# A change to a kernel

A Trainium2 kernel in raw Bass. Each change is traced through the code before it is run; then its result is given, and at the end why.

## The inputs

From the reference program:

~~~python
kernel_name = 'mk_gnn_ffn_d1_gnn_r16_01e7d6'
~~~

The reference program's inputs, by name, type and shape:

~~~text
x: float32 [625, 512]
src: int32 [10625]
dst: int32 [10625]
L0_gnn_eps: float32 []
L0_gnn_W1: float32 [512, 1024]
L0_gnn_b1: float32 [1024]
L0_gnn_g1: float32 [1024]
L0_gnn_be1: float32 [1024]
L0_gnn_W2: float32 [1024, 512]
L0_gnn_b2: float32 [512]
L0_gnn_g2: float32 [512]
L0_gnn_be2: float32 [512]
L0_ffn_Wr: float32 [512, 64]
L0_ffn_sWg: float32 [2, 512, 512]
L0_ffn_sWu: float32 [2, 512, 512]
L0_ffn_sWd: float32 [2, 512, 512]
L0_ffn_Wg: float32 [64, 512, 512]
L0_ffn_Wu: float32 [64, 512, 512]
L0_ffn_Wd: float32 [64, 512, 512]
~~~

## The kernel

This version passes the check below. Parts that the changes do not touch are left out, as marked.

~~~python
import concourse.bass as bass
from concourse import mybir
from contextlib import ExitStack
f32 = mybir.dt.float32
f32r = mybir.dt.float32r
bf16 = mybir.dt.bfloat16
i16 = mybir.dt.int16
i32 = mybir.dt.int32
u32 = mybir.dt.uint32
ALU = mybir.AluOpType
ACT = mybir.ActivationFunctionType
AX = mybir.AxisListType
def gnn_moe_kernel(nc, x_in, src_in, dst_in, eps_in, W1, b1, g1, be1, W2, b2, g2, be2,
                   Wr, sWg, sWu, sWd, Wg, Wu, Wd, out):
    N, D = x_in.shape
    NE = src_in.shape[0]
    H = W1.shape[1]
    E = Wg.shape[0]
    NS = sWg.shape[0]
    TOPK = 6
    EPS = 1e-5
    P = 125
    T = N // P
    C = NE // P
    assert N == T * P and NE == C * P and D == 512 and H == 2 * D and E == 64
    KD = D // 128
    KH = H // 128
    U = 11
    CP = -(-C // U) * U
    HALF = 314
    NP = 2 * HALF
    CAP = 88
    TILES = -(-N // CAP)
    ROWS = TILES * CAP
    DUMMY = N
    TAB = DUMMY + CAP
    MAXOV = 128
    NR = 9
    NSH = NS * T
    ITEM0 = 4 + 3 * NS
    ITEMS = ITEM0 + 3 * E
    ctx = ExitStack()
    with ctx:
        base = [-(-nc.sbuf_base // 64) * 64]
        def region(size):
            at = base[0]
            base[0] = at + -(-size // 64) * 64
            assert base[0] <= nc.sbuf_usable_end, base[0]
            return at
        class Region:
            def __init__(self, size):
                self.start, self.end = region(size), 0
                self.end = base[0]
                self.at = self.start
            def rewind(self):
                self.at = self.start
            def place(self, name, shape, dt):
                n = mybir.dt.size(dt)
                for s in shape[1:]:
                    n *= s
                t = nc.alloc_sbuf_tensor_at(name, shape, dt, offset=self.at)
                self.at += -(-n // 32) * 32
                assert self.at <= self.end, (name, self.at - self.end)
                return t
        rMisc = Region(11136)
        rX = Region(T * D * 4)
        rH0 = Region(T * D * 4)
        rAT = Region(T * N * 4)
        rHT = Region(2 * KD * NP * 4 + 64)
# ... lines 70 to 79 left out
        before = m("before", [P, P], bf16)
# ... lines 81 to 92 left out
        after = m("after", [C, 1], f32)
# ... lines 94 to 105 left out
        vtmp = m("vtmp", [128, T], f32)
        marks = m("marks", [1, T + 2], f32)
        bscale = m("bscale", [128, KH + KD], f32)
        bshift = m("bshift", [128, KH + KD], f32)
        ovrow = m("ovrow", [1, 2 * MAXOV + 1], i32)
        lidx = m("lidx", [CAP, 1], i32)
        gidx = [m(f"gidx{i}", [CAP, 1], i32) for i in range(2)]
        sidx = [m(f"sidx{i}", [CAP, 1], i32) for i in range(2)]
        wr_f = m("wr_f", [128, KD, E], f32)
        wr_hi = m("wr_hi", [128, KD, E], f32r)
        wr_lo = m("wr_lo", [128, KD, E], f32r)
        x_sb = rX.place("x_sb", [P, T, D], f32)
        h0 = rH0.place("h0", [P, T, D], f32)
        rH0.rewind()
# ... lines 120 to 147 left out
        ysb = [rWin.place(f"ysb{i}", [CAP, D], f32) for i in range(2)]
# ... lines 149 to 179 left out
        ocol = rOh.place("ocol", [128, 6], f32)
        idx_sb = rOh.place("idx_sb", [CAP, E], i32)
        gate_sb = rOh.place("gate_sb", [CAP, E], f32)
        lcol = rOh.place("lcol", [CAP, 2], f32)
        iota64 = rOh.place("iota64", [128, E], f32)
        rowoff = rOh.place("rowoff", [128, E], f32)
        rHT.rewind()
        src_i = rHT.place("src_i", [C, P], i32)
        dstf = rHT.place("dstf", [C, P], f32)
        srcf = rHT.place("srcf", [C, P], f32)
        zrows = rHT.place("zrows", [CAP, D], f32)
        dst_i = rHT.place("dst_i", [C, P], i32)
        ps = ctx.enter_context(nc.psum_tensor("ps", [128, 8, 512], f32))
        x_tab = nc.dram_tensor("x_tab", [TAB, D], f32, kind="Internal").ap()
        out_tab = nc.dram_tensor("out_tab", [TAB, D], f32, kind="Internal").ap()
        slots = nc.dram_tensor("slots", [E * ROWS, 2], f32, kind="Internal").ap()
        def sem(name):
            return ctx.enter_context(nc.semaphore(name))
        s_edges, s_x, s_vec, s_eps, s_wr = (sem(n) for n in
                                            ("edges_in", "x_in", "vectors_in", "eps_in", "router_in"))
        s_raw = [sem(f"raw_in{i}") for i in range(NR)]
        s_pre = sem("prefilled")
# ... lines 202 to 219 left out
        s_acc = sem("base_sum")
        s_hi, s_lo = sem("weights_hi"), sem("weights_lo")
        s_g, s_u, s_th, s_d, s_tx = (sem(n) for n in ("gate_product", "up_product", "h_T", "down_product", "x_T"))
        s_silu, s_mul, s_hhi, s_hlo, s_y = (sem(n) for n in ("silu_done", "h_done", "h_hi", "h_lo", "y_ready"))
        s_xg = [sem(f"x_gathered{i}") for i in range(2)]
        s_xhi, s_xlo = sem("x_hi"), sem("x_lo")
        s_col = sem("index_column")
        s_go = sem("indirect_let_through")
        s_tab, s_scat, s_lc, s_li, s_out = (sem(n) for n in (
            "out_tab_base", "y_added", "extra_slots_in", "extra_index", "out_done"))
        W1v = W1.rearrange("(k p) n -> p k n", p=128)
        W2v = W2.rearrange("(k p) n -> p k n", p=128)
        first = [W1v[:, :, 0:512], W1v[:, :, 512:1024], W2v[:, 0:KD, :], W2v[:, KD:KH, :]]
        for s in range(NS):
            first += [w[s].rearrange("(k p) n -> p k n", p=128) for w in (sWg, sWu, sWd)]
        experts = [w.rearrange("e (k p) n -> e p k n", p=128) for w in (Wg, Wu, Wd)]
        G_, U_, D_ = 1, 2, 0
        PAIRS = (E - 2) // 2
        SIX = 6
        ROUNDS = (E - 4) // SIX
        assert 3 * SIX % NR == 0 and SIX % 2 == 0 and ROUNDS * SIX == E - 4
        uses = [len([i for i in range(ITEMS) if i % NR == s]) for s in range(NR)]
        def item_of(r, j):
            return ITEM0 + 3 * j - 1 + r
        def slot_of(r, j):
            return item_of(r, j) % NR
        def count_of(r, j, i=None):
            first_round = 16 * (item_of(r, j) // NR + 1)
            return first_round if i is None else i * (16 * 3 * SIX // NR) + first_round
        block = ctx.enter_context(nc.Block())
        @block.sync
        def _(sp):
            sp.dma_start(dst_i[:], dst_in.rearrange("(c p) -> c p", p=P)).then_inc(s_edges, 16)
            sp.dma_start(src_i[:], src_in.rearrange("(c p) -> c p", p=P)).then_inc(s_edges, 16)
            sp.dma_start(x_sb[:], x_in.rearrange("(t p) d -> p t d", p=P)).then_inc(s_x, 16)
            for i in range(2):
                sp.dma_start(raw[i][:], first[i]).then_inc(s_raw[i], 16)
            sp.wait_ge(s_adj, T)
            for i in range(2, ITEM0):
                if i >= NR:
                    sp.wait_ge(s_lo, i - NR + 1)
                if i == 6:
                    sp.wait_ge(s_z, KH + KD)
                if i == 7:
                    sp.wait_ge(s_acc, 1)
                    sp.wait_ge(s_xtab, 16)
                if i == 8:
                    sp.wait_ge(s_dest, 1)
                sp.dma_start(raw[i % NR][:], first[i]).then_inc(s_raw[i % NR], 16)
            for r, i in ((0, ITEM0), (1, ITEM0 + 1)):
                sp.wait_ge(s_lo, i - NR + 1)
                sp.dma_start(raw[i % NR][:], experts[r][0]).then_inc(s_raw[i % NR], 16)
            def load_step(j, c):
                for r in range(3):
                    slot = slot_of(r, c)
                    sp.wait_ge(s_lo, item_of(r, j) - NR + 1)
                    sp.dma_start(raw[slot][:], experts[r][j if r < 2 else j - 1]).then_inc(s_raw[slot], 16)
            for j in range(1, 4):
                load_step(j, j)
            with sp.Fori(0, ROUNDS) as i:
                for c in range(4, 4 + SIX):
                    load_step(i * SIX + c, c)
            sp.wait_ge(s_lo, ITEMS - NR)
            sp.dma_start(raw[(ITEMS - 1) % NR][:], experts[2][E - 1]).then_inc(s_raw[(ITEMS - 1) % NR], 16)
            sp.wait_ge(s_ov, 1)
            total = sp.value_load(ovrow[0:1, 2 * MAXOV:2 * MAXOV + 1], min_val=0, max_val=MAXOV)
            with sp.If(total > 0):
                with sp.Fori(0, total) as o:
                    e = sp.value_load(ovrow[0:1, bass.ds(o, 1)], min_val=0, max_val=E - 1)
                    sp.wait_ge(s_lo, o * 3 + ITEMS)
                    for r in range(3):
                        sp.dma_start(raw[r][:], experts[r][e]).then_inc(s_raw[r], 16)
            sp.wait_ge(s_scat, total * 16 + 16 * E)
            sp.dma_start(out.rearrange("(a b) d -> a (b d)", b=5), out_tab[0:N, :].rearrange("(a b) d -> a (b d)", b=5)).then_inc(s_out, 16)
            sp.wait_ge(s_out, 16)
        @block.gpsimd
        def _(pool):
            g = nc.gpsimd
            g.iota(iota16[:], pattern=[[1, N]], base=0, channel_multiplier=0).then_inc(s_cst, 1)
            g.memset(ident[:], 0.0).then_inc(s_cst, 1)
            pool.wait_ge(s_cst, 2)
# ... lines 301 to 309 left out
            g.iota(lpre[:, :, 0], pattern=[[0, TILES], [1, CAP]], base=DUMMY, channel_multiplier=0,
                   **imp).then_inc(s_cst, 1)
            g.memset(zrows[:], 0.0).then_inc(s_cst, 1)
            pool.wait_ge(s_cst, 10)
            g.dma_start(slots.rearrange("(e r) v -> e (r v)", r=ROWS),
                        lpre[:].rearrange("e r v -> e (r v)")).then_inc(s_pre, 16)
            g.dma_start(x_tab[DUMMY:TAB, :], zrows[:]).then_inc(s_pre, 16)
            g.dma_start(out_tab[DUMMY:TAB, :], zrows[:]).then_inc(s_pre, 16)
            g.memset(before[:], 1.0).then_inc(s_cst, 1)
            pool.wait_ge(s_cst, 11)
            g.affine_select(out=before[:], in_=before[:], compare_op=ALU.is_gt, fill=0.0, base=0,
                            pattern=[[1, P]], channel_multiplier=-1).then_inc(s_cst, 1)
            g.memset(ones_b[:], 1.0).then_inc(s_cst, 1)
            pool.wait_ge(s_xn, T)
            g.dma_start(x_tab[0:N, :].rearrange("(t p) d -> p t d", p=P), xn[:]).then_inc(s_xtab, 16)
            pool.wait_ge(s_z, KH + KD)
            g.iota(iota64[:], pattern=[[1, E]], base=0, channel_multiplier=0, **imp).then_inc(s_cst, 1)
            g.iota(rowoff[:], pattern=[[ROWS, E]], base=0, channel_multiplier=0, **imp).then_inc(s_cst, 1)
            g.iota(pair[:, :, 0].rearrange("p (k t) -> p k t", t=T), pattern=[[0, TOPK], [P, T]], base=0,
                   channel_multiplier=1, **imp).then_inc(s_cst, 1)
            pool.wait_ge(s_dest, 1)
            pool.wait_ge(s_cst, 16)
            pool.wait_ge(s_pre, 48)
            for n in range(TOPK * T):
                g.indirect_dma_start(out=slots, out_offset=bass.IndirectOffsetOnAxis(ap=dest_i[:, n:n + 1].bitcast(u32), axis=0),
                                     in_=pair[:, n, :], in_offset=None).then_inc(s_sct, 16)
            pool.wait_ge(s_sct, 16 * TOPK * T)
            g.dma_start(ltile[:], slots.rearrange("(e r) v -> e r v", r=ROWS)[:, 0:CAP, :]).then_inc(s_lst, 16)
            pool.wait_ge(s_xtab, 16)
            pool.wait_ge(s_idx, 1)
            def gather(j, h, copies):
                g.tensor_copy(gidx[h][:], idx_sb[:, bass.ds(j, 1)]).then_inc(s_col, 1)
                pool.wait_ge(s_col, copies)
                pool.sem_inc(s_go, 1)
                g.indirect_dma_start(out=xg[h][:], out_offset=None, in_=x_tab,
                                     in_offset=bass.IndirectOffsetOnAxis(ap=gidx[h][:].bitcast(u32), axis=0)
                                     ).then_inc(s_xg[h], 16)
            def scatter(j, h, copies):
                g.tensor_copy(sidx[h][:], idx_sb[:, bass.ds(j, 1)]).then_inc(s_col, 1)
                pool.wait_ge(s_col, copies)
                pool.wait_ge(s_y, j + (NSH + 1))
                if not isinstance(j, int) or j >= 1:
                    pool.wait_ge(s_scat, j * 16)
                pool.sem_inc(s_go, 1)
                g.indirect_dma_start(out=out_tab, out_offset=bass.IndirectOffsetOnAxis(ap=sidx[h][:].bitcast(u32), axis=0),
                                     in_=ysb[h][:], in_offset=None, compute_op=ALU.add).then_inc(s_scat, 16)
            gather(0, 0, 1)
            gather(1, 1, 2)
            pool.wait_ge(s_y, NSH)
            g.dma_start(out_tab[0:N, :].rearrange("(t p) d -> p t d", p=P), x_sb[:]).then_inc(s_tab, 16)
            pool.wait_ge(s_tab, 16)
            pool.wait_ge(s_tx, 1)
            gather(2, 0, 3)
            pool.wait_ge(s_tx, 2)
            gather(3, 1, 4)
            pool.wait_ge(s_tx, 3)
            gather(4, 0, 5)
            scatter(0, 0, 6)
            with pool.Fori(0, (E - 6) // 2) as i:
                for h in range(2):
                    pool.wait_ge(s_tx, i * 2 + (h + 4))
                    gather(i * 2 + (5 + h), 1 - h, i * 4 + (7 + 2 * h))
                    scatter(i * 2 + (1 + h), 1 - h, i * 4 + (8 + 2 * h))
            pool.wait_ge(s_tx, E - 2)
            gather(E - 1, 1, 2 * E - 5)
            for j in range(E - 5, E):
                scatter(j, j % 2, E + j + 1)
            pool.wait_ge(s_scat, 16 * E)
            pool.wait_ge(s_ov, 1)
            total = pool.value_load(ovrow[0:1, 2 * MAXOV:2 * MAXOV + 1], min_val=0, max_val=MAXOV)
            with pool.If(total > 0):
                with pool.Fori(0, total) as o:
                    at = pool.value_load(ovrow[0:1, bass.ds(o + MAXOV, 1)], min_val=0, max_val=E * ROWS - CAP)
                    g.dma_start(lcol[:], slots[bass.ds(at, CAP), :]).then_inc(s_lc, 16)
                    pool.wait_ge(s_li, o + 1)
                    pool.sem_inc(s_go, 1)
                    g.indirect_dma_start(out=xg[0][:], out_offset=None, in_=x_tab,
                                         in_offset=bass.IndirectOffsetOnAxis(ap=lidx[:, 0:1].bitcast(u32), axis=0)
                                         ).then_inc(s_xg[0], 16)
                    pool.wait_ge(s_y, o + (NSH + E + 1))
                    pool.sem_inc(s_go, 1)
                    g.indirect_dma_start(out=out_tab, out_offset=bass.IndirectOffsetOnAxis(ap=lidx[:, 0:1].bitcast(u32), axis=0),
                                         in_=ysb[0][:], in_offset=None, compute_op=ALU.add).then_inc(s_scat, 16)
                    pool.wait_ge(s_scat, o * 16 + 16 * (E + 1))
        @block.scalar
        def _(act):
            sc = nc.scalar
            at = 0
            for v, k in ((b1, KH), (g1, KH), (be1, KH), (b2, KD), (g2, KD), (be2, KD)):
                act.dma_start(vrows[at:at + k, :], v.rearrange("(k p) -> k p", p=128)).then_inc(s_vec, 16)
# ... lines 400 to 404 left out
            def split_hi(slot, use, buf):
                act.wait_ge(s_raw[slot], use)
                sc.activation(wt_hi[buf][:], raw[slot][:], ACT.Copy).then_inc(s_hi, 1)
            def a_copy(b):
                act.wait_ge(s_adj, b + 1)
                if b == 0:
                    act.wait_ge(s_pre, 48)
                else:
                    act.wait_ge(s_aT, b)
                q = 2 * (b % 2)
                sc.activation(ablk[:, 0:4 * P], ps[0:P, q, 0:4 * P], ACT.Copy).then_inc(s_ac, 1)
                sc.activation(ablk[:, 4 * P:N], ps[0:P, q + 1, 0:P], ACT.Copy).then_inc(s_ac, 1)
            def at_copy(b):
                act.wait_ge(s_aT, b + 1)
                if b >= 2:
                    act.wait_ge(s_agg, b - 1)
                sc.activation(aT[b % 2][:, 0:4, :], ps[0:P, 4, 0:4 * P].rearrange("p (s n) -> p s n", s=4),
                              ACT.Copy).then_inc(s_atc, 1)
                sc.activation(aT[b % 2][:, 4, :], ps[0:P, 7, 0:P], ACT.Copy).then_inc(s_atc, 1)
            def agg_hi(b):
                act.wait_ge(s_agg, b + 1)
                sc.activation(hT_hi[:, :, b * P:(b + 1) * P],
                              ps[:, 5, 0:KD * P].rearrange("p (k n) -> p k n", k=KD), ACT.Copy).then_inc(s_hhiT, 1)
# ... lines 428 to 442 left out
            def z_copy(i, dst, bias):
                act.wait_ge(s_z, i + 1)
                q = 2 * (i % 2)
                sc.activation(dst.rearrange("p (h n) -> p h n", h=2), ps[:, q:q + 2, 0:HALF], ACT.Identity,
                              bias=vcols[:, bias:bias + 1]).then_inc(s_zc, 1)
# ... lines 448 to 493 left out
            def silu(J, h, m_):
                act.wait_ge(s_g, J + 1)
                if not isinstance(J, int) or J >= 2:
                    act.wait_ge(s_th, J - 1)
                sc.activation(hs[h][0:m_, :], ps[0:m_, 0, :], ACT.Silu).then_inc(s_silu, 1)
            def h_hi(J, m_):
                act.wait_ge(s_th, J + 1)
                if not isinstance(J, int) or J >= 1:
                    act.wait_ge(s_d, J)
                sc.activation(hTj_hi[:, :, 0:m_], ps[:, 3, 0:KD * m_].rearrange("p (k n) -> p k n", k=KD),
                              ACT.Copy).then_inc(s_hhi, 1)
# ... lines 505 to 521 left out
            def x_hi(j, h):
                act.wait_ge(s_tx, j + 1)
                if not isinstance(j, int) or j >= 2:
                    act.wait_ge(s_u, j + (NSH - 1))
                sc.activation(xT_hi[h][:], ps[:, 5, 0:KD * CAP].rearrange("p (k n) -> p k n", k=KD),
                              ACT.Copy).then_inc(s_xhi, 1)
            def y_copy(j, h, gate):
                act.wait_ge(s_d, j + (NSH + 1))
                if not isinstance(j, int) or j >= 2:
                    act.wait_ge(s_scat, j * 16 - 16)
                sc.activation(ysb[h][:], ps[0:CAP, 2, :], ACT.Copy, scale=gate).then_inc(s_y, 1)
            x_hi(0, 0)
            h_hi(NSH - 1, P)
            def step(j, c, i=None):
                J = j + NSH
                h = c % 2
                silu(J, h, CAP)
                if c > 0:
                    h_hi(J - 1, CAP)
                if c < E - 1:
                    x_hi(j + 1, 1 - h)
                    split_hi(slot_of(0, c + 1), count_of(0, c + 1, i), G_)
                    act.wait_ge(s_u, J + 1)
                    split_hi(slot_of(1, c + 1), count_of(1, c + 1, i), U_)
                    act.wait_ge(s_d, J)
                    split_hi(slot_of(2, c + 1), count_of(2, c + 1, i), D_)
                else:
                    act.wait_ge(s_d, J)
                    split_hi((ITEMS - 1) % NR, 16 * uses[(ITEMS - 1) % NR], D_)
                if c > 0:
                    y_copy(j - 1, 1 - h, gate_sb[:, bass.ds(j - 1, 1)])
            for j in range(3):
                step(j, j)
            with act.Fori(0, ROUNDS) as i:
                for c in range(3, 3 + SIX):
                    step(i * SIX + c, c, i)
            step(E - 1, E - 1)
            h_hi(NSH + E - 1, CAP)
            y_copy(E - 1, 1, gate_sb[:, E - 1:E])
            act.wait_ge(s_ov, 1)
            total = act.value_load(ovrow[0:1, 2 * MAXOV:2 * MAXOV + 1], min_val=0, max_val=MAXOV)
            with act.If(total > 0):
                with act.Fori(0, total) as o:
                    for r, buf in enumerate((G_, U_, D_)):
                        act.wait_ge(s_raw[r], o * 16 + 16 * (uses[r] + 1))
                        act.wait_ge(s_d, o + (NSH + E))
                        sc.activation(wt_hi[buf][:], raw[r][:], ACT.Copy).then_inc(s_hi, 1)
                    x_hi(o + E, 0)
                    silu(o + (NSH + E), 0, CAP)
                    h_hi(o + (NSH + E), CAP)
                    act.wait_ge(s_scat, o * 16 + 16 * E)
                    y_copy(o + E, 0, lcol[:, 1:2])
        @block.vector
        def _(dve):
            v = nc.vector
            n_v = [0]
            def link(ins):
                n_v[0] += 1
                ins.then_inc(s_v, 1)
                dve.wait_ge(s_v, n_v[0])
# ... lines 582 to 595 left out
            link(v.tensor_scalar(after[:], pidx[0:C, :], 1.0, None, ALU.add))
            v.tensor_scalar(bounds[:, 0:T], touch[:], fromend[:], None, ALU.mult).then_inc(s_bnd, 1)
            v.tensor_scalar(bounds[:, T:2 * T], touch[:], after[:], None, ALU.mult).then_inc(s_bnd, 1)
            dve.wait_ge(s_edgeT, 1)
            v.tensor_copy(dcol[:, 0:C], ps[0:P, 6, 0:C])
            link(v.tensor_copy(scol[:, 0:C], ps[0:P, 6, C:2 * C]))
            def sources(a, b):
                for c in range(a, b):
                    v.tensor_scalar(oh[:, c, :], iota16[0:P, :], scol[:, c:c + 1], None, ALU.is_equal).then_inc(s_oh, 1)
            FIRST = 2
            sources(0, 9)
            dve.wait_ge(s_bndT, 1)
            v.tensor_reduce(bmax[:], ps[0:2 * T, 7, 0:C], axis=AX.X, op=ALU.max).then_inc(s_bmx, 1)
            sources(9, FIRST * U)
            dve.wait_ge(s_bmxT, 1)
# ... lines 611 to 629 left out
            def more_sources(b):
                made = FIRST if b == 0 else dve.value_load(brow_i[0:1, 2 * T + b - 1:2 * T + b],
                                                           min_val=FIRST, max_val=CP // U)
                want = dve.value_load(brow_i[0:1, 2 * T + b:2 * T + b + 1], min_val=FIRST, max_val=CP // U)
                with dve.If(want > made):
                    with dve.Fori(0, want - made) as i:
                        for u in range(U):
                            c = nc.s_assert_within((i + made) * U + u, u, CP - U + u,
                                                   skip_runtime_bounds_check_because="groups made <= CP / U")
                            v.tensor_scalar(oh[:, bass.ds(c, 1), :].rearrange("p a n -> p (a n)"), iota16[0:P, :],
                                            scol[:, bass.ds(c, 1)], None, ALU.is_equal).then_inc(s_oh, 1)
            def windows(b):
                lo = dve.value_load(brow_i[0:1, b:b + 1], min_val=0, max_val=C - 1)
                n = dve.value_load(brow_i[0:1, T + b:T + b + 1], min_val=1, max_val=CP // U)
                if b >= 1:
                    dve.wait_ge(s_adj, b)
                with dve.Fori(0, n) as i:
                    c = nc.s_assert_within(lo + i * U, 0, CP - U,
                                           skip_runtime_bounds_check_because="lo + U n <= CP")
                    v.tensor_tensor(win[:, bass.ds(i * U, U), :],
                                    iota16[0:P, b * P:(b + 1) * P].unsqueeze(1).broadcast_to([P, U, P]),
                                    dcol[:, bass.ds(c, U)].unsqueeze(2).broadcast_to([P, U, P]),
                                    ALU.is_equal).then_inc(s_win, 1)
            def newton(n, m_):
                link(v.reciprocal(rstd[0:m_, 0:n], vroot[0:m_, 0:n]))
                link(v.tensor_tensor(vtmp[0:m_, 0:n], rstd[0:m_, 0:n], rstd[0:m_, 0:n], ALU.mult))
                link(v.tensor_tensor(vtmp[0:m_, 0:n], vtmp[0:m_, 0:n], veps[0:m_, 0:n], ALU.mult))
                link(v.tensor_scalar(vtmp[0:m_, 0:n], vtmp[0:m_, 0:n], -0.5, 1.5, ALU.mult, ALU.add))
                link(v.tensor_tensor(rstd[0:m_, 0:n], rstd[0:m_, 0:n], vtmp[0:m_, 0:n], ALU.mult))
            def layernorm(dst, src, roots, done):
# ... lines 660 to 664 left out
                link(v.memset(marks[:, T:T + 1], 0.0))
                v.tensor_scalar(veps[0:P, :], mv[0:P, :, 1], EPS, None, ALU.add).then_inc(s_var, 1)
                dve.wait_ge(s_root, roots)
                newton(T, P)
# ... lines 669 to 684 left out
            def at_diag(b):
                dve.wait_ge(s_atc, 2 * b + 2)
                sl = aT[b % 2][:, b, :]
                v.scalar_tensor_tensor(sl, ident[0:P, 0:P], eps1[:], sl, ALU.mult, ALU.add).then_inc(s_at, 1)
            def agg_lo(b):
                dve.wait_ge(s_hhiT, b + 1)
                v.tensor_tensor(hT_lo[:, :, b * P:(b + 1) * P],
                                ps[:, 5, 0:KD * P].rearrange("p (k n) -> p k n", k=KD),
                                hT_hi[:, :, b * P:(b + 1) * P].bitcast(f32), ALU.subtract).then_inc(s_hT, 1)
            def split_lo(slot, i, buf):
                dve.wait_ge(s_hi, i + 2)
                v.tensor_tensor(wt_lo[buf][:], raw[slot][:], wt_hi[buf][:].bitcast(f32),
                                ALU.subtract).then_inc(s_lo, 1)
            dve.wait_ge(s_pre, 48)
            v.memset(hT_hi[:, :, N:NP].bitcast(f32), 0.0)
            v.memset(hT_lo[:, :, N:NP].bitcast(f32), 0.0)
            for b in range(2, T):
                if b >= 3:
                    more_sources(b)
                    windows(b)
                at_diag(b - 2)
                if b >= 3:
                    agg_lo(b - 3)
            v.tensor_tensor(x_sb[:], x_sb[:], h0[:], ALU.add).then_inc(s_v, 1)
            n_v[0] += 1
            at_diag(T - 2)
# ... lines 711 to 717 left out
            def bn_stats_of(z, i):
                dve.wait_ge(s_zc, i + 1)
                v.bn_stats(st6[:, 0, :], z[:, 0:HALF])
                link(v.bn_stats(st6[:, 1, :], z[:, HALF:N]))
                link(v.bn_aggr(mv[:, 0, :], st6[:, 0:2, :].rearrange("p a b -> p (a b)")))
                v.tensor_scalar(veps[:, 0:1], mv[:, 0, 1:2], EPS, None, ALU.add).then_inc(s_var, 1)
            def bn_scale(i, gam, bet):
                dve.wait_ge(s_root, i + 2)
                newton(1, 128)
                link(v.tensor_tensor(bscale[:, i:i + 1], rstd[:, 0:1], vcols[:, gam:gam + 1], ALU.mult))
                link(v.tensor_tensor(vtmp[:, 0:1], mv[:, 0, 0:1], bscale[:, i:i + 1], ALU.mult))
                v.tensor_tensor(bshift[:, i:i + 1], vcols[:, bet:bet + 1], vtmp[:, 0:1], ALU.subtract).then_inc(s_sc, 1)
# ... lines 730 to 740 left out
            def x1_piece(d):
                q = 4 + 2 * (d % 2)
                dve.wait_ge(s_h2T, d + 1)
                v.tensor_tensor(x_sb[:, 0:4, d * 128:(d + 1) * 128], x_sb[:, 0:4, d * 128:(d + 1) * 128],
                                ps[0:P, q, :].rearrange("p (t n) -> p t n", t=4), ALU.add)
                v.tensor_tensor(x_sb[:, 4, d * 128:(d + 1) * 128], x_sb[:, 4, d * 128:(d + 1) * 128],
                                ps[0:P, q + 1, 0:128], ALU.add).then_inc(s_x1, 1)
            bn_stats_of(z2[:, 0, :], KH)
            for d in range(KD):
# ... lines 750 to 787 left out
            def route_mask():
                dve.wait_ge(s_cst, 16)
                link(v.tensor_tensor(ohk[:], iota64[0:P, :].unsqueeze(1).unsqueeze(1).broadcast_to([P, TOPK, T, E]),
                                     top8f[:, :, 0:TOPK].rearrange("p t k -> p k t").unsqueeze(3)
                                     .broadcast_to([P, TOPK, T, E]), ALU.is_equal))
                with nc.allow_low_precision(reason="sums of zeros and at most a single one"):
                    v.tensor_reduce(maskb[:], ohk[:].rearrange("p k t e -> p t e k"), axis=AX.X,
                                    op=ALU.add).then_inc(s_mask, 1)
            def route_dest():
                dve.wait_ge(s_pos, 1)
                link(v.tensor_tensor(slotv[:], ps[0:P, 6, 0:T * E].rearrange("p (t e) -> p t e", t=T),
                                     rowoff[0:P, :].unsqueeze(1).broadcast_to([P, T, E]), ALU.add))
                for k in range(TOPK):
                    v.tensor_tensor(prod[:, k, :, :], ohk[:, k, :, :], slotv[:], ALU.mult)
                link(v.memset(marks[:, T:T + 1], 0.0))
                link(v.tensor_reduce(dest[:], prod[:], axis=AX.X, op=ALU.add))
                v.tensor_copy(dest_i[:], dest[:].rearrange("p k t -> p (k t)")).then_inc(s_dest, 1)
# ... lines 805 to 820 left out
            def route_rows():
                dve.wait_ge(s_ovT, 1)
                v.tensor_copy(ovrow[:, 0:2 * MAXOV], ps[0:1, 4, 0:2 * MAXOV])
                link(v.tensor_copy(ovrow[:, 2 * MAXOV:2 * MAXOV + 1], incl[0:1, E - 1:E]))
                v.memset(marks[:, T + 1:T + 2], 0.0).then_inc(s_ov, 1)
            def route_index():
                dve.wait_ge(s_lstT, 1)
                link(v.tensor_copy(gate_sb[:], ps[0:CAP, 4, E:2 * E]))
                v.tensor_copy(idx_sb[:], ps[0:CAP, 4, 0:E]).then_inc(s_idx, 1)
            def mult(J, h, m_):
                dve.wait_ge(s_silu, J + 1)
                dve.wait_ge(s_u, J + 1)
                v.tensor_tensor(hs[h][0:m_, :], hs[h][0:m_, :], ps[0:m_, 1, :], ALU.mult).then_inc(s_mul, 1)
            def h_lo(J, m_):
                dve.wait_ge(s_hhi, J + 1)
                v.tensor_tensor(hTj_lo[:, :, 0:m_], ps[:, 3, 0:KD * m_].rearrange("p (k n) -> p k n", k=KD),
                                hTj_hi[:, :, 0:m_].bitcast(f32), ALU.subtract).then_inc(s_hlo, 1)
            def y_add(q):
                dve.wait_ge(s_d, q + 1)
                if q == 0:
                    dve.wait_ge(s_acc, 1)
                if q >= T:
                    dve.wait_ge(s_y, q - T + 1)
                v.tensor_tensor(x_sb[:, q % T, :], x_sb[:, q % T, :], ps[0:P, 2, :], ALU.add).then_inc(s_y, 1)
            plan = {0: route_top, 1: route_mask, 2: route_dest, 3: route_extra, 5: route_rows, 8: route_index}
            for q in range(NSH):
# ... lines 847 to 861 left out
            def x_lo(j, h):
                dve.wait_ge(s_xhi, j + 1)
                v.tensor_tensor(xT_lo[h][:], ps[:, 5, 0:KD * CAP].rearrange("p (k n) -> p k n", k=KD),
                                xT_hi[h][:].bitcast(f32), ALU.subtract).then_inc(s_xlo, 1)
# ... lines 866 to 869 left out
            def step(j, c):
                J = j + NSH
                h = c % 2
                if c > 0:
                    h_lo(J - 1, CAP)
                if c < E - 1:
                    x_lo(j + 1, 1 - h)
                    split_lo(slot_of(0, c + 1), item_of(0, j + 1), G_)
                    mult(J, h, CAP)
                    split_lo(slot_of(1, c + 1), item_of(1, j + 1), U_)
                    split_lo(slot_of(2, c + 1), item_of(2, j + 1), D_)
                else:
                    mult(J, h, CAP)
                    split_lo((ITEMS - 1) % NR, ITEMS - 1, D_)
# ... lines 884 to 888 left out
            step(E - 1, E - 1)
            h_lo(NSH + E - 1, CAP)
            total = dve.value_load(ovrow[0:1, 2 * MAXOV:2 * MAXOV + 1], min_val=0, max_val=MAXOV)
            with dve.If(total > 0):
                with dve.Fori(0, total) as o:
                    dve.wait_ge(s_lc, o * 16 + 16)
                    dve.wait_ge(s_scat, o * 16 + 16 * E)
                    v.tensor_copy(lidx[:], lcol[:, 0:1]).then_inc(s_li, 1)
                    for r, buf in enumerate((G_, U_, D_)):
                        split_lo(r, o * 3 + (ITEMS + r), buf)
                    x_lo(o + E, 0)
                    mult(o + (NSH + E), 0, CAP)
                    h_lo(o + (NSH + E), CAP)
        @block.tensor
        def _(pe):
            t_ = nc.tensor
            pe.wait_ge(s_cst, 3)
            pe.wait_ge(s_edgef, 2)
            t_.transpose(ps[0:P, 6, 0:C], dstf[:], ident[0:C, 0:C])
            t_.transpose(ps[0:P, 6, C:2 * C], srcf[:], ident[0:C, 0:C]).then_inc(s_edgeT, 1)
# ... lines 909 to 912 left out
            NV = 3 * (KH + KD)
# ... lines 914 to 943 left out
            def a_transpose(b):
                pe.wait_ge(s_ac, 2 * b + 2)
                if b >= 1:
                    pe.wait_ge(s_atc, 2 * b)
                for s in range(T):
                    o = ps[0:P, 4, s * P:(s + 1) * P] if s < 4 else ps[0:P, 7, 0:P]
                    last = t_.transpose(o, ablk[:, s * P:(s + 1) * P], ident[0:P, 0:P])
                last.then_inc(s_aT, 1)
            def aggregate(b):
                pe.wait_ge(s_at, b + 1)
                pe.wait_ge(s_h0, T)
                if b >= 1:
                    pe.wait_ge(s_hT, b)
                for d in range(KD):
                    for s in range(T):
                        last = t_.matmul(ps[:, 5, d * P:(d + 1) * P], h0[:, s, d * 128:(d + 1) * 128],
                                         aT[b % 2][:, s, :], start=(s == 0), stop=(s == T - 1))
                last.then_inc(s_agg, 1)
# ... lines 962 to 970 left out
            def split_product(outs, terms, relu=False):
                n = len(terms)
                for k, (ah, al, bh, bl) in enumerate(terms):
                    if relu:
                        pe.wait_ge(s_rlo, k + 1)
                        if k == KD:
                            pe.wait_ge(s_lo, 4)
                    for p_, (a, b) in enumerate(((ah, bh), (ah, bl), (al, bh))):
                        for o, r in zip(outs, b):
                            last = t_.matmul(o, a, r, start=(k == 0 and p_ == 0), stop=(k == n - 1 and p_ == 2))
                return last
            def halves(t, k):
                return [t[:, k, 0:HALF], t[:, k, HALF:NP]]
# ... lines 984 to 995 left out
            def h2_transpose(d):
                q = 4 + 2 * (d % 2)
                pe.wait_ge(s_r, KH + d + 1)
                if d >= 2:
                    pe.wait_ge(s_x1, d - 1)
                for t in range(T):
                    last = t_.transpose(ps[0:P, q + t // 4, (t % 4) * 128:(t % 4 + 1) * 128],
                                        z2[:, d, t * P:(t + 1) * P], ident[:])
                last.then_inc(s_h2T, 1)
# ... lines 1005 to 1038 left out
            def product(bank, m_, lhi, llo, buf, done):
                split_product([ps[0:m_, bank, :]],
                              [(lhi(k), llo(k), [wt_hi[buf][:, k, :]], [wt_lo[buf][:, k, :]])
                               for k in range(KD)]).then_inc(done, 1)
            def gate(J, m_, lhi, llo):
                if not isinstance(J, int) or J >= 1:
                    pe.wait_ge(s_silu, J)
                product(0, m_, lhi, llo, G_, s_g)
            def up(J, m_, lhi, llo):
                if not isinstance(J, int) or J >= 1:
                    pe.wait_ge(s_mul, J)
                product(1, m_, lhi, llo, U_, s_u)
            def h_transpose(J, h, m_):
                pe.wait_ge(s_mul, J + 1)
                if not isinstance(J, int) or J >= 1:
                    pe.wait_ge(s_hlo, J)
                for k in range(KD):
                    last = t_.transpose(ps[:, 3, k * m_:(k + 1) * m_], hs[h][0:m_, k * 128:(k + 1) * 128],
                                        ident[0:m_, 0:m_])
                last.then_inc(s_th, 1)
            def down(J, m_):
                pe.wait_ge(s_hlo, J + 1)
                if not isinstance(J, int) or J >= 1:
                    pe.wait_ge(s_y, J)
                product(2, m_, lambda k: hTj_hi[:, k, 0:m_], lambda k: hTj_lo[:, k, 0:m_], D_, s_d)
            def positions():
                pe.wait_ge(s_mask, 1)
                for t in range(T):
                    for s in range(t + 1):
                        last = t_.matmul(ps[0:P, 6, t * E:(t + 1) * E], before[:] if s == t else ones_b[:, 0:P],
                                         maskb[:, s, :], start=(s == 0), stop=(s == t))
                for s in range(T):
                    last = t_.matmul(ps[:, 7, 0:E], ones_b[:], maskb[:, s, :], start=(s == 0), stop=(s == T - 1))
                last.then_inc(s_pos, 1)
            def extra_rows():
                pe.wait_ge(s_ovc, 1)
                pe.wait_ge(s_exp, T)
                for r in range(2):
                    last = t_.transpose(ps[0:1, 4, r * MAXOV:(r + 1) * MAXOV], ocol[:, r:r + 1], ident[:])
                last.then_inc(s_ovT, 1)
            def list_columns():
                pe.wait_ge(s_lst, 16)
                pe.wait_ge(s_ov, 1)
                for r in range(2):
                    last = t_.transpose(ps[0:CAP, 4, r * E:(r + 1) * E], ltile[:, :, r], ident[0:E, 0:E])
                last.then_inc(s_lstT, 1)
            def x_transpose(j, h, use):
                pe.wait_ge(s_xg[h], use)
                if not isinstance(j, int) or j >= 1:
                    pe.wait_ge(s_xlo, j)
                for k in range(KD):
                    last = t_.transpose(ps[:, 5, k * CAP:(k + 1) * CAP], xg[h][:, k * 128:(k + 1) * 128],
                                        ident[0:CAP, 0:CAP])
                last.then_inc(s_tx, 1)
# ... lines 1093 to 1123 left out
            def step(j, h, hn, xuse, first_=False, last_=False):
                J = j + NSH
                i = item_of(0, j)
                if first_:
                    pe.wait_ge(s_lo, ITEM0 + 1)
                else:
                    pe.wait_ge(s_lo, i + 1)
                if first_:
                    pe.wait_ge(s_xlo, 1)
                else:
                    pe.wait_ge(s_xlo, j + 1)
                lhi = lambda k: xT_hi[h][:, k, :]
                llo = lambda k: xT_lo[h][:, k, :]
                gate(J, CAP, lhi, llo)
                if not first_:
                    h_transpose(J - 1, hn, CAP)
                if not last_:
                    x_transpose(j + 1, hn, xuse)
                if first_:
                    pe.wait_ge(s_lo, ITEM0 + 2)
                else:
                    pe.wait_ge(s_lo, i + 2)
                up(J, CAP, lhi, llo)
                if not first_:
                    pe.wait_ge(s_lo, i + 3)
                    down(J - 1, CAP)
# ... lines 1150 to 1169 left out
_INS = ['x', 'src', 'dst', 'L0_gnn_eps', 'L0_gnn_W1', 'L0_gnn_b1', 'L0_gnn_g1', 'L0_gnn_be1', 'L0_gnn_W2',
        'L0_gnn_b2', 'L0_gnn_g2', 'L0_gnn_be2', 'L0_ffn_Wr', 'L0_ffn_sWg', 'L0_ffn_sWu', 'L0_ffn_sWd',
        'L0_ffn_Wg', 'L0_ffn_Wu', 'L0_ffn_Wd']
def kernel(**inputs):
# ... lines 1174 to 1179 left out
    for name in _INS:
# ... lines 1181 to 1184 left out
        args.append(nc.dram_tensor(f"in_{name}", a.shape, _mybir.dt.from_np(a.dtype), kind="ExternalInput").ap())
    n, d = inputs['x'].shape
    args.append(nc.dram_tensor("out_0", (n, d), _mybir.dt.float32, kind="ExternalOutput").ap())
# ... lines 1188 to 1191 left out
~~~

## The check

Each version is built for the chip and then run in the instruction-level simulator with its race detector on. The run must end, and the outputs must be finite and agree with the reference within bounds. A version can fail by a data race, a semaphore race, a deadlock, NaN or inf, wrong values, a read of memory that it has not written, or a refusal by the build. The simulator fills memory that was never written with NaN and refuses most reads of bytes that still belong to an earlier tile.

## Change 1, to the kernel above

~~~diff
--- before.py
+++ after.py
@@ -37,6 +37,7 @@
     MAXOV = 128
     NR = 9
     NSH = NS * T
+    PRE = 6 * 16
     ITEM0 = 4 + 3 * NS
     ITEMS = ITEM0 + 3 * E
     ctx = ExitStack()
@@ -109,8 +110,6 @@
         bshift = m("bshift", [128, KH + KD], f32)
         ovrow = m("ovrow", [1, 2 * MAXOV + 1], i32)
         lidx = m("lidx", [CAP, 1], i32)
-        gidx = [m(f"gidx{i}", [CAP, 1], i32) for i in range(2)]
-        sidx = [m(f"sidx{i}", [CAP, 1], i32) for i in range(2)]
         wr_f = m("wr_f", [128, KD, E], f32)
         wr_hi = m("wr_hi", [128, KD, E], f32r)
         wr_lo = m("wr_lo", [128, KD, E], f32r)
@@ -183,15 +182,18 @@
         lcol = rOh.place("lcol", [CAP, 2], f32)
         iota64 = rOh.place("iota64", [128, E], f32)
         rowoff = rOh.place("rowoff", [128, E], f32)
+        rH0.rewind()
+        rAT.rewind()
+        sums = [rH0.place("sum0", [P, T, D], f32), rAT.place("sum1", [P, T, D], f32)]
         rHT.rewind()
         src_i = rHT.place("src_i", [C, P], i32)
         dstf = rHT.place("dstf", [C, P], f32)
         srcf = rHT.place("srcf", [C, P], f32)
-        zrows = rHT.place("zrows", [CAP, D], f32)
+        zrows = rHT.place("zrows", [P, D], f32)
         dst_i = rHT.place("dst_i", [C, P], i32)
         ps = ctx.enter_context(nc.psum_tensor("ps", [128, 8, 512], f32))
         x_tab = nc.dram_tensor("x_tab", [TAB, D], f32, kind="Internal").ap()
-        out_tab = nc.dram_tensor("out_tab", [TAB, D], f32, kind="Internal").ap()
+        out_tab = [nc.dram_tensor(f"out_tab{i}", [TAB, D], f32, kind="Internal").ap() for i in range(2)]
         slots = nc.dram_tensor("slots", [E * ROWS, 2], f32, kind="Internal").ap()
         def sem(name):
             return ctx.enter_context(nc.semaphore(name))
@@ -223,10 +225,11 @@
         s_silu, s_mul, s_hhi, s_hlo, s_y = (sem(n) for n in ("silu_done", "h_done", "h_hi", "h_lo", "y_ready"))
         s_xg = [sem(f"x_gathered{i}") for i in range(2)]
         s_xhi, s_xlo = sem("x_hi"), sem("x_lo")
-        s_col = sem("index_column")
         s_go = sem("indirect_let_through")
-        s_tab, s_scat, s_lc, s_li, s_out = (sem(n) for n in (
-            "out_tab_base", "y_added", "extra_slots_in", "extra_index", "out_done"))
+        s_scat = [sem(f"y_added{i}") for i in range(2)]
+        s_sum = [sem(f"sums_in{i}") for i in range(2)]
+        s_fin0, s_fin, s_lc, s_li, s_out = (sem(n) for n in (
+            "out_tile_half", "out_tile", "extra_slots_in", "extra_index", "out_done"))
         W1v = W1.rearrange("(k p) n -> p k n", p=128)
         W2v = W2.rearrange("(k p) n -> p k n", p=128)
         first = [W1v[:, :, 0:512], W1v[:, :, 512:1024], W2v[:, 0:KD, :], W2v[:, KD:KH, :]]
@@ -289,9 +292,14 @@
                     sp.wait_ge(s_lo, o * 3 + ITEMS)
                     for r in range(3):
                         sp.dma_start(raw[r][:], experts[r][e]).then_inc(s_raw[r], 16)
-            sp.wait_ge(s_scat, total * 16 + 16 * E)
-            sp.dma_start(out.rearrange("(a b) d -> a (b d)", b=5), out_tab[0:N, :].rearrange("(a b) d -> a (b d)", b=5)).then_inc(s_out, 16)
-            sp.wait_ge(s_out, 16)
+            sp.wait_ge(s_scat[1], 8 * E)
+            sp.wait_ge(s_scat[0], total * 16 + 8 * E)
+            sp.dma_start(sums[0][:], out_tab[0][0:N, :].rearrange("(t p) d -> p t d", p=P)).then_inc(s_sum[0], 16)
+            sp.dma_start(sums[1][:], out_tab[1][0:N, :].rearrange("(t p) d -> p t d", p=P)).then_inc(s_sum[1], 16)
+            for t in range(T):
+                sp.wait_ge(s_fin, t + 1)
+                sp.dma_start(out[t * P:(t + 1) * P, :], x_sb[:, t, :]).then_inc(s_out, 16)
+            sp.wait_ge(s_out, 16 * T)
         @block.gpsimd
         def _(pool):
             g = nc.gpsimd
@@ -313,8 +321,11 @@
             pool.wait_ge(s_cst, 10)
             g.dma_start(slots.rearrange("(e r) v -> e (r v)", r=ROWS),
                         lpre[:].rearrange("e r v -> e (r v)")).then_inc(s_pre, 16)
-            g.dma_start(x_tab[DUMMY:TAB, :], zrows[:]).then_inc(s_pre, 16)
-            g.dma_start(out_tab[DUMMY:TAB, :], zrows[:]).then_inc(s_pre, 16)
+            g.dma_start(x_tab[DUMMY:TAB, :], zrows[0:CAP, :]).then_inc(s_pre, 16)
+            for tab in out_tab:
+                g.dma_start(tab[0:N, :].rearrange("(t p) d -> p t d", p=P),
+                            zrows[:].unsqueeze(1).broadcast_to([P, T, D])).then_inc(s_pre, 16)
+                g.dma_start(tab[DUMMY:TAB, :], zrows[0:CAP, :]).then_inc(s_pre, 16)
             g.memset(before[:], 1.0).then_inc(s_cst, 1)
             pool.wait_ge(s_cst, 11)
             g.affine_select(out=before[:], in_=before[:], compare_op=ALU.is_gt, fill=0.0, base=0,
@@ -329,7 +340,7 @@
                    channel_multiplier=1, **imp).then_inc(s_cst, 1)
             pool.wait_ge(s_dest, 1)
             pool.wait_ge(s_cst, 16)
-            pool.wait_ge(s_pre, 48)
+            pool.wait_ge(s_pre, PRE)
             for n in range(TOPK * T):
                 g.indirect_dma_start(out=slots, out_offset=bass.IndirectOffsetOnAxis(ap=dest_i[:, n:n + 1].bitcast(u32), axis=0),
                                      in_=pair[:, n, :], in_offset=None).then_inc(s_sct, 16)
@@ -337,44 +348,29 @@
             g.dma_start(ltile[:], slots.rearrange("(e r) v -> e r v", r=ROWS)[:, 0:CAP, :]).then_inc(s_lst, 16)
             pool.wait_ge(s_xtab, 16)
             pool.wait_ge(s_idx, 1)
-            def gather(j, h, copies):
-                g.tensor_copy(gidx[h][:], idx_sb[:, bass.ds(j, 1)]).then_inc(s_col, 1)
-                pool.wait_ge(s_col, copies)
+            def gather(j):
+                h = j % 2
+                if j >= 2:
+                    pool.wait_ge(s_tx, j - 1)
                 pool.sem_inc(s_go, 1)
                 g.indirect_dma_start(out=xg[h][:], out_offset=None, in_=x_tab,
-                                     in_offset=bass.IndirectOffsetOnAxis(ap=gidx[h][:].bitcast(u32), axis=0)
+                                     in_offset=bass.IndirectOffsetOnAxis(ap=idx_sb[:, j:j + 1].bitcast(u32), axis=0)
                                      ).then_inc(s_xg[h], 16)
-            def scatter(j, h, copies):
-                g.tensor_copy(sidx[h][:], idx_sb[:, bass.ds(j, 1)]).then_inc(s_col, 1)
-                pool.wait_ge(s_col, copies)
+            def scatter(j):
+                h = j % 2
                 pool.wait_ge(s_y, j + (NSH + 1))
-                if not isinstance(j, int) or j >= 1:
-                    pool.wait_ge(s_scat, j * 16)
+                if j >= 2:
+                    pool.wait_ge(s_scat[h], j // 2 * 16)
                 pool.sem_inc(s_go, 1)
-                g.indirect_dma_start(out=out_tab, out_offset=bass.IndirectOffsetOnAxis(ap=sidx[h][:].bitcast(u32), axis=0),
-                                     in_=ysb[h][:], in_offset=None, compute_op=ALU.add).then_inc(s_scat, 16)
-            gather(0, 0, 1)
-            gather(1, 1, 2)
-            pool.wait_ge(s_y, NSH)
-            g.dma_start(out_tab[0:N, :].rearrange("(t p) d -> p t d", p=P), x_sb[:]).then_inc(s_tab, 16)
-            pool.wait_ge(s_tab, 16)
-            pool.wait_ge(s_tx, 1)
-            gather(2, 0, 3)
-            pool.wait_ge(s_tx, 2)
-            gather(3, 1, 4)
-            pool.wait_ge(s_tx, 3)
-            gather(4, 0, 5)
-            scatter(0, 0, 6)
-            with pool.Fori(0, (E - 6) // 2) as i:
-                for h in range(2):
-                    pool.wait_ge(s_tx, i * 2 + (h + 4))
-                    gather(i * 2 + (5 + h), 1 - h, i * 4 + (7 + 2 * h))
-                    scatter(i * 2 + (1 + h), 1 - h, i * 4 + (8 + 2 * h))
-            pool.wait_ge(s_tx, E - 2)
-            gather(E - 1, 1, 2 * E - 5)
-            for j in range(E - 5, E):
-                scatter(j, j % 2, E + j + 1)
-            pool.wait_ge(s_scat, 16 * E)
+                g.indirect_dma_start(out=out_tab[h], out_offset=bass.IndirectOffsetOnAxis(ap=idx_sb[:, j:j + 1].bitcast(u32), axis=0),
+                                     in_=ysb[h][:], in_offset=None, compute_op=ALU.add).then_inc(s_scat[h], 16)
+            for j in range(E + 4):
+                if j < E:
+                    gather(j)
+                if j >= 4:
+                    scatter(j - 4)
+            pool.wait_ge(s_scat[0], 8 * E)
+            pool.wait_ge(s_scat[1], 8 * E)
             pool.wait_ge(s_ov, 1)
             total = pool.value_load(ovrow[0:1, 2 * MAXOV:2 * MAXOV + 1], min_val=0, max_val=MAXOV)
             with pool.If(total > 0):
@@ -388,9 +384,9 @@
                                          ).then_inc(s_xg[0], 16)
                     pool.wait_ge(s_y, o + (NSH + E + 1))
                     pool.sem_inc(s_go, 1)
-                    g.indirect_dma_start(out=out_tab, out_offset=bass.IndirectOffsetOnAxis(ap=lidx[:, 0:1].bitcast(u32), axis=0),
-                                         in_=ysb[0][:], in_offset=None, compute_op=ALU.add).then_inc(s_scat, 16)
-                    pool.wait_ge(s_scat, o * 16 + 16 * (E + 1))
+                    g.indirect_dma_start(out=out_tab[0], out_offset=bass.IndirectOffsetOnAxis(ap=lidx[:, 0:1].bitcast(u32), axis=0),
+                                         in_=ysb[0][:], in_offset=None, compute_op=ALU.add).then_inc(s_scat[0], 16)
+                    pool.wait_ge(s_scat[0], o * 16 + 8 * E + 16)
         @block.scalar
         def _(act):
             sc = nc.scalar
@@ -408,7 +404,7 @@
             def a_copy(b):
                 act.wait_ge(s_adj, b + 1)
                 if b == 0:
-                    act.wait_ge(s_pre, 48)
+                    act.wait_ge(s_pre, PRE)
                 else:
                     act.wait_ge(s_aT, b)
                 q = 2 * (b % 2)
@@ -525,10 +521,10 @@
                     act.wait_ge(s_u, j + (NSH - 1))
                 sc.activation(xT_hi[h][:], ps[:, 5, 0:KD * CAP].rearrange("p (k n) -> p k n", k=KD),
                               ACT.Copy).then_inc(s_xhi, 1)
-            def y_copy(j, h, gate):
+            def y_copy(j, h, gate, before):
                 act.wait_ge(s_d, j + (NSH + 1))
-                if not isinstance(j, int) or j >= 2:
-                    act.wait_ge(s_scat, j * 16 - 16)
+                if not isinstance(before, int) or before >= 1:
+                    act.wait_ge(s_scat[h], before * 16)
                 sc.activation(ysb[h][:], ps[0:CAP, 2, :], ACT.Copy, scale=gate).then_inc(s_y, 1)
             x_hi(0, 0)
             h_hi(NSH - 1, P)
@@ -549,7 +545,8 @@
                     act.wait_ge(s_d, J)
                     split_hi((ITEMS - 1) % NR, 16 * uses[(ITEMS - 1) % NR], D_)
                 if c > 0:
-                    y_copy(j - 1, 1 - h, gate_sb[:, bass.ds(j - 1, 1)])
+                    y_copy(j - 1, 1 - h, gate_sb[:, bass.ds(j - 1, 1)],
+                           (c - 1) // 2 if i is None else i * (SIX // 2) + (c - 1) // 2)
             for j in range(3):
                 step(j, j)
             with act.Fori(0, ROUNDS) as i:
@@ -557,7 +554,7 @@
                     step(i * SIX + c, c, i)
             step(E - 1, E - 1)
             h_hi(NSH + E - 1, CAP)
-            y_copy(E - 1, 1, gate_sb[:, E - 1:E])
+            y_copy(E - 1, 1, gate_sb[:, E - 1:E], (E - 1) // 2)
             act.wait_ge(s_ov, 1)
             total = act.value_load(ovrow[0:1, 2 * MAXOV:2 * MAXOV + 1], min_val=0, max_val=MAXOV)
             with act.If(total > 0):
@@ -569,8 +566,7 @@
                     x_hi(o + E, 0)
                     silu(o + (NSH + E), 0, CAP)
                     h_hi(o + (NSH + E), CAP)
-                    act.wait_ge(s_scat, o * 16 + 16 * E)
-                    y_copy(o + E, 0, lcol[:, 1:2])
+                    y_copy(o + E, 0, lcol[:, 1:2], o + E // 2)
         @block.vector
         def _(dve):
             v = nc.vector
@@ -695,7 +691,7 @@
                 dve.wait_ge(s_hi, i + 2)
                 v.tensor_tensor(wt_lo[buf][:], raw[slot][:], wt_hi[buf][:].bitcast(f32),
                                 ALU.subtract).then_inc(s_lo, 1)
-            dve.wait_ge(s_pre, 48)
+            dve.wait_ge(s_pre, PRE)
             v.memset(hT_hi[:, :, N:NP].bitcast(f32), 0.0)
             v.memset(hT_lo[:, :, N:NP].bitcast(f32), 0.0)
             for b in range(2, T):
@@ -892,13 +888,20 @@
             with dve.If(total > 0):
                 with dve.Fori(0, total) as o:
                     dve.wait_ge(s_lc, o * 16 + 16)
-                    dve.wait_ge(s_scat, o * 16 + 16 * E)
+                    dve.wait_ge(s_scat[0], o * 16 + 8 * E)
                     v.tensor_copy(lidx[:], lcol[:, 0:1]).then_inc(s_li, 1)
                     for r, buf in enumerate((G_, U_, D_)):
                         split_lo(r, o * 3 + (ITEMS + r), buf)
                     x_lo(o + E, 0)
                     mult(o + (NSH + E), 0, CAP)
                     h_lo(o + (NSH + E), CAP)
+            dve.wait_ge(s_sum[0], 16)
+            for t in range(T):
+                v.tensor_tensor(x_sb[:, t, :], x_sb[:, t, :], sums[0][:, t, :], ALU.add).then_inc(s_fin0, 1)
+            dve.wait_ge(s_sum[1], 16)
+            for t in range(T):
+                dve.wait_ge(s_fin0, t + 1)
+                v.tensor_tensor(x_sb[:, t, :], x_sb[:, t, :], sums[1][:, t, :], ALU.add).then_inc(s_fin, 1)
         @block.tensor
         def _(pe):
             t_ = nc.tensor
~~~

### Trace

1. The hunks in diff order.
- New constant `PRE = 96`.
- `gidx`/`sidx` go away.
- `sums[0]` is placed in rH0 and `sums[1]` in rAT, each [125,5,512] f32. `zrows` grows from 88 to 125 partitions.
- `out_tab` becomes two DRAM tables.
- Semaphores: `s_col` and `s_tab` leave; `s_scat[2]`, `s_sum[2]`, `s_fin0`, `s_fin` arrive.
- SP tail: loads both tables, then stores `out` per tile from `x_sb`.
- Pool: zero fills of both tables; waits on `s_pre` become `PRE`.
- Pool: gather/scatter unrolled, with index columns read straight from `idx_sb`. The base store of `x_sb` is removed.
- Overflow scatter goes to table 0.
- ACT: `a_copy` wait, and `y_copy(j, h, gate, before)`.
- DVE: `PRE` wait, `lidx` wait, ten final adds.

2. `s_pre` count. Increments: slots 16, x_tab dummy 16, then two per table for two tables, 64. The total is 96 = `6 * 16`. The printed waiters (`a_copy(0)`, DVE before the `hT_hi` memset, Pool before the slot scatters) all use `PRE`. Pool issues all six after `s_cst` 10 with no further wait between, so no cycle forms.

3. Could `zrows` be overwritten while its fills still read it? It shares rHT with `hT_hi`/`hT_lo`. Those are written by ACT `agg_hi`, after `a_copy(0)` waited for 96, and by DVE after its own wait for 96. Per-partition bytes stay 2048, so `dst_i` keeps its offset. `g.memset(zrows[:], 0.0)` covers all 125 partitions before `s_cst` 10. The fill source has a zero step; the Trainium skill's DMA page says a source may repeat, while a destination must name each element once. Here the destination covers rows t*125+p once each. Fills are complete before the first `scatter`.

4. Placement. `sums` need 5*512*4 = 10240 bytes. rH0 is 10240; rAT is 5*625*4 = 12500. Both fit, and no region grows. Semaphores grow by a net three.

5. Gathers. j=0 and j=1 go without a tx wait, one per buffer. j=2 waits `s_tx` 1, so the transpose of expert 0 has left `xg[0]`. j=33 waits 32, covering expert 31 of `xg[1]`. j=63 waits 62, covering expert 61. The old numbers match: `gather(2,...)` after 1, last after `E - 2`. Index columns come from `idx_sb`, written by DVE before `s_idx` 1, and the passing loop read the same tile to its end. A [88,1] int32 column bitcast to u32 has the same form as `dest_i[:, n:n + 1]`.

6. Scatters. j=0 and j=1 hit different tables and different semaphores. j=2 waits `s_scat[0]` 16; j=33 waits `s_scat[1]` 256, the 16 earlier odd ones; j=63 waits 31*16 = 496. So each table has one accumulate in flight, which meets the skill's warning about an accumulate beside another access of its bytes. No two in-flight DMAs share one of these semaphores either.

7. Does `y_copy` overwrite `ysb` too soon? It needs every earlier scatter of that parity finished.
- Step c=1: expert 0, before=0, no wait.
- c=3, i=0: expert 2, before=1, buffer `1 - h` = 0, wait 16; scatter 0 is done.
- c=8, i=5: expert 37, before = 15+3 = 18; odd experts 1..35 number 18.
- c=3, i=9: expert 56, before = 27+1 = 28; even experts 0..54 number 28.
- Expert 63: before 31, wait 496.
- Overflow o: 32+o on buffer 0.

All equal the exact number of predecessors.

8. Deadlock among Pool, PE, ACT? Pool's order is gather(4), scatter(0), gather(5), scatter(1), up to gather(63), scatter(59), then scatters 60..63. This is the old loop's order. gather(j) needs transpose j-2, issued in PE step j-3. scatter(j-4) needs `y_copy(j-4)` from ACT step j-3. ACT's wait for expert j looks back to scatter j-2. Every edge points backward.

9. Removed waits. `s_y` >= NSH on Pool disappears, but `scatter(0)` waits NSH+1. `s_y` has DVE then ACT increments. ACT's first waits `s_d` NSH+1, and PE `down` waits `s_y` J before that product, so the increments stay ordered. `s_tab` guarded the old store's read of `x_sb`, which no longer exists.

10. Is `x_sb` still alive at the end? Its only printed use of rX has no rewind; placements at 120 to 147 are left out. `s_tab`, the former completion of its last reader, was waited on only by Pool. `xg` was already filled by gathers 0 and 1 before that store, and `ysb` is in rWin. Nothing printed shows a later owner of rX.

11. What may still use rH0 or rAT when SP loads the sums? SP waits `s_scat[1]` 512 and `s_scat[0]` total*16+512. The final scatters follow `s_y`, the final `y_copy`, `s_d` and PE's last `down`. PE waited for `s_hlo` and `s_lo`, hence DVE's last work and ACT's splits. Any raw slot or product operand there is consumed, and every input DMA landed before its split. `xn`'s store was waited through `s_xtab`, and pair/slot traffic through `s_sct` 480. The cover holds for total > 0 too, since each overflow scatter closes through the same chain.

12. Overflow. Pool waits both parities at 512, so `xg[0]` is free. DVE writes `lidx` after `s_scat[0]` 512+16o, when the previous scatter using it is done. Pool ends each pass at o*16+528, before `lcol` is reloaded. `lcol`'s gate was read before `s_y`.

13. Final adds. `s_sum[0]` 16 precedes tile reads of `sums[0]`; `s_fin0` t+1 precedes the second read and write of `x_sb[:, t, :]`. The earlier `y_add` writes are ordered through `s_y`, Pool, `s_scat`, SP and `s_sum`. SP stores tile t after `s_fin` t+1; later adds touch other tiles. Both operands start at partition 0, so the quadrant hazard is absent. Rows map as t*125+p on load and on store. The value is base + even + odd + overflow, each once. `s_out` is waited only at its full 80.

14. Name check: `before` inside `y_copy` is a local parameter; PE's `before[:]` remains the outer tile. Each use of `h` within the new helpers is defined.

15. The riskiest new access is the load into `sums[0]`/`sums[1]` over reused regions. It is closed by `sp.wait_ge(s_scat[1], 8 * E)` with `sp.wait_ge(s_scat[0], total * 16 + 8 * E)`. No fault follows from the printed lines; the forecast is a pass, with some doubt left by unseen placements.

Verdict before the run: it passes the check (chance of passing: 88 in 100).

### Result

The version passed the check. It also gave the right result on a Trainium2 chip.

## Why change 1 passed

A near version failed with a data race:

~~~text
RaceCondition: Single-core race (core 0)
WRITE(sidx0_89) without proper synchronization with prior op READ(sidx0_89) that updates y_added0 to 16, but this WRITE only waited on y_added0 >= 0.
Prior Instruction I-588 :  PL DMACopy out=[dt.float32@out_tab0_set:[[512, 713], [1, 512]]] in=[dt.float32@ysb0_118_set:[[512, 88], [1, 512]], dt.uint32@sidx0_89_set:[[1, 88], [1, 1]], R[Pool_last_index_586]] queue=qPoolDynamic mode=Copy oob_is_err=True cce_op=AluOpType.add single_packet=False ant_dge_precooked=False  update:S[y_added0]+=16
[cut]
~~~

From that version to this one (the hunks that bear on the fault; 2 others are left out):

~~~diff
--- before.py
+++ after.py
@@ -111,6 +111,4 @@
         ovrow = m("ovrow", [1, 2 * MAXOV + 1], i32)
         lidx = m("lidx", [CAP, 1], i32)
-        gidx = [m(f"gidx{i}", [CAP, 1], i32) for i in range(2)]
-        sidx = [m(f"sidx{i}", [CAP, 1], i32) for i in range(2)]
         wr_f = m("wr_f", [128, KD, E], f32)
         wr_hi = m("wr_hi", [128, KD, E], f32r)
@@ -353,38 +349,25 @@
             pool.wait_ge(s_xtab, 16)
             pool.wait_ge(s_idx, 1)
-            def gather(j, h, copies):
-                g.tensor_copy(gidx[h][:], idx_sb[:, bass.ds(j, 1)]).then_inc(s_col, 1)
-                pool.wait_ge(s_col, copies)
+            def gather(j):
+                h = j % 2
+                if j >= 2:
+                    pool.wait_ge(s_tx, j - 1)
                 pool.sem_inc(s_go, 1)
                 g.indirect_dma_start(out=xg[h][:], out_offset=None, in_=x_tab,
-                                     in_offset=bass.IndirectOffsetOnAxis(ap=gidx[h][:].bitcast(u32), axis=0)
+                                     in_offset=bass.IndirectOffsetOnAxis(ap=idx_sb[:, j:j + 1].bitcast(u32), axis=0)
                                      ).then_inc(s_xg[h], 16)
-            def scatter(j, h, copies, before):
-                g.tensor_copy(sidx[h][:], idx_sb[:, bass.ds(j, 1)]).then_inc(s_col, 1)
-                pool.wait_ge(s_col, copies)
+            def scatter(j):
+                h = j % 2
                 pool.wait_ge(s_y, j + (NSH + 1))
-                if not isinstance(before, int) or before >= 1:
-                    pool.wait_ge(s_scat[h], before * 16)
+                if j >= 2:
+                    pool.wait_ge(s_scat[h], j // 2 * 16)
                 pool.sem_inc(s_go, 1)
-                g.indirect_dma_start(out=out_tab[h], out_offset=bass.IndirectOffsetOnAxis(ap=sidx[h][:].bitcast(u32), axis=0),
+                g.indirect_dma_start(out=out_tab[h], out_offset=bass.IndirectOffsetOnAxis(ap=idx_sb[:, j:j + 1].bitcast(u32), axis=0),
                                      in_=ysb[h][:], in_offset=None, compute_op=ALU.add).then_inc(s_scat[h], 16)
-            gather(0, 0, 1)
-            gather(1, 1, 2)
-            pool.wait_ge(s_tx, 1)
-            gather(2, 0, 3)
-            pool.wait_ge(s_tx, 2)
-            gather(3, 1, 4)
-            pool.wait_ge(s_tx, 3)
-            gather(4, 0, 5)
-            scatter(0, 0, 6, 0)
-            with pool.Fori(0, (E - 6) // 2) as i:
-                for h in range(2):
-                    pool.wait_ge(s_tx, i * 2 + (h + 4))
-                    gather(i * 2 + (5 + h), 1 - h, i * 4 + (7 + 2 * h))
-                    scatter(i * 2 + (1 + h), 1 - h, i * 4 + (8 + 2 * h), i + h)
-            pool.wait_ge(s_tx, E - 2)
-            gather(E - 1, 1, 2 * E - 5)
-            for j in range(E - 5, E):
-                scatter(j, j % 2, E + j + 1, j // 2)
+            for j in range(E + 4):
+                if j < E:
+                    gather(j)
+                if j >= 4:
+                    scatter(j - 4)
             pool.wait_ge(s_scat[0], 8 * E)
             pool.wait_ge(s_scat[1], 8 * E)
~~~

The easiest place to break is the lifetime of the index column that an asynchronous scatter reads. In the starting kernel `scatter` copied into `sidx[h]` before its own `s_scat` wait. It was safe because scatter 1 had waited for `s_scat` 16 on the single semaphore, so scatter 0 was complete before scatter 2 rewrote `sidx[0]`.

The near version split the semaphore by parity but kept the copy ahead of `pool.wait_ge(s_scat[h], before * 16)`. Scatter 1 then waited only on `y_added1`. The rewrite of `sidx[0]` had only `y_added0 >= 0` behind it; it is scatter 2's `g.tensor_copy`, the next write of that buffer after scatter 0, which raises `y_added0` to 16. The message names that WRITE against the read by I-588, which raises `y_added0` to 16. `s_col` counts copies, not DMA reads.

This version passes `idx_sb[:, j:j + 1]` directly. `route_index` fills it before `s_idx` 1 and no printed line rewrites it, so no column is recycled. The accumulates keep their order through `pool.wait_ge(s_scat[h], j // 2 * 16)`, and both table loads wait for all scatters.

The deciding rule is in the message: a rewrite must be synchronized with the DMA that reads the bytes, for instance by a wait on its semaphore or through an engine that has waited for it. The DMA page agrees that only the full completion count proves a DMA finished. The near version's behaviour on a chip: not run.

The trace in hindsight. The forecast was right. Step 5 holds the deciding fact, that index columns come from `idx_sb`, filled before `s_idx` 1. It never asked what removing the `sidx` copies avoided, and step 15 named the `sums` loads as riskiest instead, so the real risk was only partly closed.

Step 10 is false in "`xg` was already filled by gathers 0 and 1 before that store": this is shown for gather 0 only. The old wait for `s_y` NSH covers gather 0, because ACT runs `x_hi(0, 0)` before `h_hi(NSH - 1, P)`, but Pool waited on no `s_xg` and nothing printed covers gather 1, which was only issued. The conclusion does not depend on it. Step 9 also misstates the old `s_tab`: its wait ordered the base write into `out_tab` before the first accumulate, rather than guarding a read of `x_sb`. That need is now met by the zero fills behind `PRE` and by the base being added on DVE. The recounted values 96, 256, 496, 480, 528 and 80 hold, as do the `y_copy` counts 1, 18, 28 and 31.

Steps 10, 11 and 15 rested partly on left-out placements; the pass settles the doubt about reuse of rX, rH0 and rAT for the checker, and the right result on the chip supports it.

To carry over. When one completion semaphore is split by parity, check every scratch buffer that the DMAs read, index columns included: a rewrite placed before the buffer's own wait may have been protected only by the other parity's wait on the shared count.
